# A change to a kernel

A Trainium2 kernel in raw Bass. Each change is traced through the code before it is run; then its result is given, and at the end why.

## The inputs

From the reference program:

~~~python
kernel_name = 'mk_early_fusion_embed_d1_tok_img1024_r4_8ea54d'
~~~

The reference program's inputs, by name, type and shape:

~~~text
x: float32 [8, 3, 224, 224]
x_txt: int32 [8, 512]
L0_tok_W1: float32 [768, 256]
L0_tok_b1: float32 [256]
L0_tok_W2: float32 [256, 256]
L0_tok_b2: float32 [256]
L0_txt_emb_table: float32 [64, 179]
L0_txt_proj_w: float32 [77, 2112]
L0_txt_proj_b: float32 [77]
L0_txt_window: float32 [64]
L0_attn_W_in: float32 [256, 768]
L0_attn_b_in: float32 [768]
L0_attn_short_w: float32 [768, 3]
L0_attn_short_b: float32 [768]
L0_attn_W1: float32 [3, 64]
L0_attn_b1: float32 [64]
L0_attn_f1: float32 [64]
L0_attn_W2: float32 [64, 64]
L0_attn_b2: float32 [64]
L0_attn_f2: float32 [64]
L0_attn_W3: float32 [64, 256]
L0_attn_b3: float32 [256]
L0_attn_filter_bias: float32 [256]
L0_attn_W_out: float32 [256, 256]
L0_attn_b_out: float32 [256]
L0_ffn_ln_gamma: float32 [256]
L0_ffn_ln_beta: float32 [256]
L0_ffn_fc1_q: int32 [256, 1024]
L0_ffn_fc1_scales: float32 [2, 1024]
L0_ffn_fc1_bias: float32 [1024]
L0_ffn_fc2_q: int32 [1024, 256]
L0_ffn_fc2_scales: float32 [8, 256]
L0_ffn_fc2_bias: float32 [256]
~~~

## The kernel

This version passes the check below. Parts that the changes do not touch are left out, as marked.

~~~python
from contextlib import ExitStack
import numpy as np
import concourse.bass as bass
from concourse import mybir
F32 = mybir.dt.float32
F32R = mybir.dt.float32r
I32 = mybir.dt.int32
ALU = mybir.AluOpType
ACT = mybir.ActivationFunctionType
B = 8
NPATCH = 196
NTXT = 512
L = NPATCH + NTXT
D = 256
KP = 768
WID = 3 * D
HID = 64
FF = 1024
V = 64
DEMB = 179
DST = D - DEMB
NF = 64
FR = 1 + NTXT // NF
KF = NF // 2 + 1
T = 118
NT = L // T
NQ = 3
BL = L // NQ
ND = 2 * BL
# ... lines 30 to 35 stand in the diff
def bc(ap, axis, n):
    ap = ap.unsqueeze(axis)
    shape = list(ap.shape)
    shape[axis] = n
    return ap.broadcast_to(shape)
class Semaphores:
# ... lines 42 to 47 stand in the diff
        self.loads_q1 = sem("loads_q1")
        self.loads_q2 = sem("loads_q2")
        self.rows_in = sem("rows_in")
        self.xp_in = sem("xp_in")
# ... lines 52 to 54 left out
        self.window_done = sem("window_done")
        self.onehot_frames = sem("onehot_frames")
        self.stft = sem("stft")
        self.squares = sem("squares")
        self.sums = sem("sums")
        self.roots = sem("roots")
        self.mags = sem("mags")
        self.enc_ready = sem("enc_ready")
        self.enc_done = sem("enc_done")
        self.fil_ready = sem("fil_ready")
        self.fil_steps = sem("fil_steps")
        self.angle_steps = sem("angle_steps")
        self.reduced = sem("reduced")
        self.sin_done = sem("sin_done")
# ... lines 69 to 72 left out
        self.kf_steps = sem("kf_steps")
# ... lines 74 to 77 left out
        self.fc1_raw = sem("fc1_raw")
        self.fc1_bias = sem("fc1_bias")
        self.fc1_fold = sem("fc1_fold")
        self.deq = sem("deq")
        self.gbias_done = sem("gbias_done")
        self.pwr_const = sem("pwr_const")
        self.h1_ready = sem("h1_ready")
        self.h1_done = sem("h1_done")
# ... lines 86 to 88 left out
        self.hb_done = sem("hb_done")
# ... lines 90 to 120 left out
        self.res_done = sem("res_done")
# ... lines 122 to 128 left out
def program(nc, a, out):
    with ExitStack() as ctx:
        def sb(name, shape, dt=F32):
            return ctx.enter_context(nc.sbuf_tensor(name, shape, dt))
# ... lines 133 to 160 stand in the diff
        h1t = sb("h1t", [128, 2, 2 * T])
        oht = sb("oht", [RB, L], F32R)
        h_all = sb("h", [128, NT * D])
        ln = sb("ln", [T, NT, D])
        xt = sb("xt", [128, 2, 2, L + 2], F32R)
        uc_all = sb("uc", [128, 6 * L])
        vt = sb("vt", [T, 2, 2, NQ, D], F32R)
        vf_all = sb("vf", [128, 4 * NQ * D])
        xf_all = sb("xf", [128, 4 * NQ * D])
        h2 = sb("h2", [T, NT, D])
        res = sb("res", [T, NT, D])
        zt = sb("zt", [128, 2, 2, L], F32R)
        at = sb("at", [128, 8, L])
        st = sb("st", [T, NT, 6])
        dif = sb("dif", [T, NT, 2])
        mv1 = sb("mv1", [T, NT, 2])
        va1 = sb("va1", [T, NT])
        rs1 = sb("rs1", [T, NT])
# ... lines 179 to 184 stand in the diff
        vf = vf_all[0:T, :].rearrange("p (j r q c) -> p j r q c", j=2, r=2, q=NQ)
        ob = vf_all[0:T, 0:NT * D].rearrange("p (t c) -> p t c", t=NT)
        yt = vf_all[:, NT * D:NT * D + 2 * L].rearrange("p (h t) -> p h t", h=2)
        ta = h2[:, :, :].rearrange("p (r q) c -> p r q c", r=2)
# ... lines 189 to 202 stand in the diff
        scale = at_all[:, 2 * FF:4 * FF]
        idf = ids[:, 0:FR * B]
        sqv = uc_all[:, 0:36 * 2 * KF].rearrange("p (g k) -> p g k", g=36)
# ... lines 206 to 238 stand in the diff
        @block.sync
        def _(sp):
# ... lines 241 to 256 stand in the diff
            sp.dma_start(scale, a["fc1_scales"].partition_broadcast(128)).then_inc(s.loads_q1, 16)
            sp.wait_ge(s.enc_done, 2)
            for bb in range(4):
                sp.dma_start(rowe[:, bb::4, :],
                             enc[FR * bb:FR * bb + FR, :, :]).then_inc(s.rows_in, 16)
            sp.wait_ge(s.fc1_split, 2)
            sp.dma_start(quant, a["fc2_q"]).then_inc(s.loads_q2, 16)
            sp.dma_start(scale, a["fc2_scales"].partition_broadcast(128)).then_inc(s.loads_q2, 16)
            def step(i, front, back):
                if back:
                    c = i - 1
                    for j in range(3):
                        sp.wait_ge(s.ob_done, 3 * c + j + 1)
                        sp.dma_start(out_v[c, :, 2 * j:2 * j + 2, :] if isinstance(c, int)
                                     else out_v[bass.ds(c, 1), :, 2 * j:2 * j + 2, :].rearrange("b p t c -> (b p) t c"),
                                     ob[:, 2 * j:2 * j + 2, :]).then_inc(s.out_done, 16)
            def prefetch(i):
                sp.wait_ge(s.h1_ready, 2 * i + 2)
# ... lines 275 to 277 left out
                sp.wait_ge(s.onehot_done, 3 * i + 1)
# ... lines 279 to 288 left out
        def _(pe):
            mm = nc.tensor.matmul
# ... lines 291 to 304 left out
            def patches_up(i):
                pe.wait_ge(s.xp_in, 16 * i + 16)
                for m in range(2):
                    for k in range(KP // 128):
                        o = mm(bk[:, 0, m * NPATCH:(m + 1) * NPATCH], w1[:, k, m * 128:(m + 1) * 128], xp[:, k, :],
                               start=(k == 0), stop=(k == KP // 128 - 1))
                    o.then_inc(s.h1_ready, 1)
            def rows(i):
                pe.wait_ge(s.onehot_done, 3 * i + 3)
                pe.wait_ge(s.h2_done, 3 * i)
                for t in range(NT):
                    dst = bk[0:T, 1 + t // 2, (t % 2) * D:(t % 2 + 1) * D]
# ... lines 317 to 352 left out
            def turn_v(i):
                for q in range(NQ):
                    pe.wait_ge(s.v_done, 2 * i + 1 + (q > 0))
                    pe.wait_ge(s.u_done, 12 * i + 9 + q)
                    for r in range(2):
# ... lines 358 to 364 stand in the diff
                    pe.wait_ge(s.vf_done, 6 * i + 5)
                pe.wait_ge(s.pw_done, 28 * i + 14 * j + 14)
                for q in range(NQ):
                    for k in range(2):
                        for f in (2 * j, 2 * j + 1):
                            o = mm(bk[:, q, k * BL:(k + 1) * BL], xf[:, f // 2, f % 2, q, k * 128:(k + 1) * 128],
# ... lines 371 to 411 left out
            def step(i, front, back):
# ... lines 413 to 449 left out
                if back:
                    down(c, 5, 6)
            def spectrum_v(i, j):
                pe.wait_ge(s.vt_done, 3 * i + 3)
# ... lines 454 to 516 stand in the diff
                step(i, True, True)
            step(B, False, True)
        @block.scalar
        def _(act):
            A = nc.scalar.activation
            def spectrum_out(n, bank, done):
                j, part = n // 3, n % 3
                bank = bk[0:T, bank, :].rearrange("p (x c) -> p x c", x=2)
# ... lines 525 to 530 stand in the diff
                  ).then_inc(s.sin_done, 1)
            def patches(i):
                act.wait_ge(s.h_ready, 3 * i)
                act.wait_ge(s.h1_ready, 2 * i + 2)
                for m in range(2):
                    A(h1t[:, m, 0:NPATCH], bk[:, 0, m * NPATCH:(m + 1) * NPATCH], ACT.Silu, bias=b1[:, m:m + 1]
                      ).then_inc(s.h1_done, 1)
            def rows(i):
                act.wait_ge(s.h2_done, 3 * i)
                for j in range(3):
                    act.wait_ge(s.h_ready, 3 * i + j + 1)
                    A(h[:, 2 * j:2 * j + 2, :], bk[0:T, 1 + j, :], ACT.Copy).then_inc(s.h_done, 1)
            def xt_high(i):
                act.wait_ge(s.u_ready, 12 * i)
                for j in range(3):
                    act.wait_ge(s.xt_ready, 3 * i + j + 1)
                    A(xt[:, 0, :, 2 + j * BL:2 + (j + 1) * BL],
                      bk[:, j, 0:2 * BL].rearrange("p (k t) -> p k t", k=2), ACT.Copy).then_inc(s.xt_hi, 1)
            def last_tap(i):
                act.wait_ge(s.y_done, 6 * i)
                for u in range(12):
                    ch, m = u // 6, (4, 5, 2, 3, 0, 1)[u % 6]
                    act.wait_ge(s.u_ready, 12 * i + u + 1)
                    A(uc[:, m, ch * CH:(ch + 1) * CH], bk[:, (3 + u) % 4, 2:CH + 2], ACT.Identity,
                      scale=gate[:, m, 3:4], bias=gbias[:, m, 0:1]).then_inc(s.u_first, 1)
# ... lines 556 to 561 left out
            def spectrum_v(i, j, rows_out):
                if j == 0:
                    act.wait_ge(s.pw_done, 28 * i)
                    act.wait_ge(s.o_ready, 3 * i)
                    act.wait_ge(s.out_done, rows_out)
# ... lines 567 to 588 stand in the diff
                spectrum_out(n, 4 + n % 4, s.kraw_done)
            rows(0)
            xt_high(0)
            act.wait_ge(s.gbias_done, 6)
            last_tap(0)
            vt_high(0)
            act.wait_ge(s.kf_steps, 12)
            spectrum_v(0, 0, 0)
            spectrum_v(0, 1, 0)
            def silu(c, lo, hi):
                for u in range(lo, hi):
                    ch, m = u // 8, u % 8
                    act.wait_ge(s.f1_ready, 16 * c + u + 1)
                    A(at[:, m, ch * CH:(ch + 1) * CH], bk[:, 4 + (3 + u) % 4, 0:CH], ACT.Silu,
                      bias=fb1[:, m:m + 1]).then_inc(s.f1_done, 1)
            def zt_high(c):
                act.wait_ge(s.f1_ready, 16 * c)
                for j in range(3):
                    act.wait_ge(s.zt_ready, 3 * c + j + 1)
                    A(zt[:, 0, :, j * BL:(j + 1) * BL], bk[:, 4 + j, 0:2 * BL].rearrange("p (k t) -> p k t", k=2),
                      ACT.Copy).then_inc(s.zt_hi, 1)
            def step(i, front, back):
# ... lines 611 to 638 left out
            act.wait_ge(s.fc1_fold, 3)
            step(1, True, True)
            with act.Fori(2, B) as i:
                step(i, True, True)
            step(B, False, True)
# ... lines 644 to 665 stand in the diff
                if c >= 2:
                    dve.wait_ge(s.sin_done, c - 1)
                v.tensor_scalar(x, bk[0:HID, 4 + c, 0:CH], ffreq[:, c // 2:c // 2 + 1], None, ALU.mult
                                ).then_inc(s.fil_steps, 1)
                dve.wait_ge(s.fil_steps, 3 * c + 1)
                v.tensor_scalar(n, x, 1.0 / (2.0 * np.pi), MAGIC, ALU.mult, ALU.add).then_inc(s.fil_steps, 1)
                dve.wait_ge(s.fil_steps, 3 * c + 2)
                v.tensor_scalar(n, n, MAGIC, None, ALU.subtract).then_inc(s.fil_steps, 1)
                dve.wait_ge(s.fil_steps, 3 * c + 3)
                for p in range(2):
                    v.scalar_tensor_tensor(out=x, in0=n, scalar=-SIN_C[p], in1=x, op0=ALU.mult, op1=ALU.add
                                           ).then_inc(s.angle_steps, 1)
                    dve.wait_ge(s.angle_steps, 3 * c + p + 1)
                v.scalar_tensor_tensor(out=x, in0=n, scalar=-SIN_C[2], in1=x, op0=ALU.mult, op1=ALU.add
                                       ).then_inc(s.angle_steps, 1)
# ... lines 681 to 710 stand in the diff
            v.tensor_tensor(gbias[:, :, 0:1], gbias[:, :, 1:2], G(3), ALU.add).then_inc(s.gbias_done, 1)
            dve.wait_ge(s.gbias_done, 2)
            v.tensor_tensor(gbias[:, :, 0:1], gbias[:, :, 0:1], G(0), ALU.mult).then_inc(s.gbias_done, 1)
            v.tensor_tensor(gbias[:, :, 1:2], gbias[:, :, 1:2], G(0), ALU.mult).then_inc(s.gbias_done, 1)
            dve.wait_ge(s.gbias_done, 4)
# ... lines 716 to 722 stand in the diff
                    re, im = vf[:, j, 0], vf[:, j, 1]
                    v.tensor_copy(kf[:, j, 0, 0, :], re[:, 0, :]).then_inc(s.kf_steps, 1)
                    v.tensor_copy(kf[:, j, 0, 1, :], im[:, 0, :]).then_inc(s.kf_steps, 1)
                    for d in (1, 2):
                        v.scalar_tensor_tensor(out=kf[:, j, d, 0, :], in0=im[:, d - 1, :], scalar=sgn[:, 1:2],
                                               in1=re[:, d, :], op0=ALU.mult, op1=ALU.add).then_inc(s.kf_steps, 1)
                        v.scalar_tensor_tensor(out=kf[:, j, d, 1, :], in0=re[:, d - 1, :], scalar=sgn[:, 0:1],
                                               in1=im[:, d, :], op0=ALU.mult, op1=ALU.add).then_inc(s.kf_steps, 1)
            def onehot(i):
                dve.wait_ge(s.ids_in, 16 * i + 16)
                dve.wait_ge(s.h_ready, 3 * i)
                v.tensor_scalar(oht[0:V, NPATCH:L], ids, iotap[:, 0:1], None, ALU.is_equal
                                ).then_inc(s.onehot_done, 1)
                src = rowe[:, i, :] if isinstance(i, int) else \
                    rowe[:, bass.ds(i, 1), :].rearrange("p b c -> p (b c)")
                split(rowb[V:V + FR, 0, DEMB:D], rowb[V:V + FR, 1, DEMB:D], src, s.onehot_done, 3 * i + 1)
            def moments(i, mv, rows_done, mv_done):
                dve.wait_ge(rows_done, 6 * i + 6)
                v.tensor_tensor(mv[:, :, 0], st[:, :, 1], st[:, :, 4], ALU.add).then_inc(mv_done, 1)
                v.tensor_tensor(dif[:, :, 0], st[:, :, 1], st[:, :, 4], ALU.subtract).then_inc(mv_done, 1)
                v.tensor_tensor(dif[:, :, 1], st[:, :, 2], st[:, :, 5], ALU.add).then_inc(mv_done, 1)
                dve.wait_ge(mv_done, 6 * i + 3)
                v.tensor_scalar(mv[:, :, 0], mv[:, :, 0], 0.5, None, ALU.mult).then_inc(mv_done, 1)
                v.scalar_tensor_tensor(out=dif[:, :, 0], in0=dif[:, :, 0], scalar=0.25, in1=dif[:, :, 0],
                                       op0=ALU.mult, op1=ALU.mult).then_inc(mv_done, 1)
# ... lines 748 to 763 left out
            def norm1(i):
                for t in range(NT):
                    dve.wait_ge(s.h_done, 3 * i + t // 2 + 1)
                    v.bn_stats(st[:, t, :], h[:, t, :]).then_inc(s.st1_done, 1)
                moments(i, mv1, s.st1_done, s.mv1_done)
                v.tensor_scalar(va1[:], mv1[:, :, 1], EPS, None, ALU.add).then_inc(s.va1_done, 1)
            def apply1(i):
                dve.wait_ge(s.rs1_done, i + 1)
                dve.wait_ge(s.zt_ready, 3 * i)
                dve.wait_ge(s.ln2_done, 6 * i)
                for t in range(NT):
                    v.tensor_scalar(ln[:, t, :], h[:, t, :], mv1[:, t, 0:1], rs1[:, t:t + 1],
                                    ALU.subtract, ALU.mult).then_inc(s.ln1_done, 1)
            def xt_low(i):
                for j in range(3):
                    dve.wait_ge(s.xt_hi, 3 * i + j + 1)
                    cols = slice(2 + j * BL, 2 + (j + 1) * BL)
                    v.tensor_tensor(xt[:, 1, :, cols], bk[:, j, 0:2 * BL].rearrange("p (k t) -> p k t", k=2),
                                    xt[:, 0, :, cols].bitcast(F32), ALU.subtract).then_inc(s.xt_done, 1)
            def zt_low(c):
                for j in range(3):
                    dve.wait_ge(s.zt_hi, 3 * c + j + 1)
                    cols = slice(j * BL, (j + 1) * BL)
                    v.tensor_tensor(zt[:, 1, :, cols], bk[:, 4 + j, 0:2 * BL].rearrange("p (k t) -> p k t", k=2),
                                    zt[:, 0, :, cols].bitcast(F32), ALU.subtract).then_inc(s.zt_done, 1)
            def vt_low(i):
                for q in range(NQ):
                    dve.wait_ge(s.vt_hi, 3 * i + q + 1)
                    v.tensor_tensor(vt[:, 1, :, q, :], bk[0:T, (3 + q) % 4, :].rearrange("p (r c) -> p r c", r=2),
                                    vt[:, 0, :, q, :].bitcast(F32), ALU.subtract).then_inc(s.vt_done, 1)
            def taps(i):
                for u in range(12):
                    ch, m = u // 6, (4, 5, 2, 3, 0, 1)[u % 6]
                    dst = uc[:, m, ch * CH:(ch + 1) * CH]
                    dve.wait_ge(s.u_first, 12 * i + u + 1)
                    v.scalar_tensor_tensor(out=dst, in0=bk[:, (3 + u) % 4, 1:CH + 1], scalar=gate[:, m, 2:3],
                                           in1=dst, op0=ALU.mult, op1=ALU.add).then_inc(s.u_tap1, 1)
                    dve.wait_ge(s.u_tap1, 12 * i + u + 1)
                    v.scalar_tensor_tensor(out=dst, in0=bk[:, (3 + u) % 4, 0:CH], scalar=gate[:, m, 1:2],
                                           in1=dst, op0=ALU.mult, op1=ALU.add).then_inc(s.u_done, 1)
                    if u == 5:
                        dve.wait_ge(s.u_done, 12 * i + 6)
                        v.tensor_tensor(uc[:, :, 0:2], uc[:, :, 0:2], gbias[:, :, 1:3], ALU.subtract
                                        ).then_inc(s.u_edge, 1)
            def product(i, j):
# ... lines 809 to 856 left out
            def residual(i):
                for j in range(3):
# ... lines 859 to 862 left out
                    v.tensor_tensor(h2[:, 2 * j:2 * j + 2, :], bk[0:T, (3 + j) % 4, :].rearrange(
                        "p (t c) -> p t c", t=2), h[:, 2 * j:2 * j + 2, :], ALU.add).then_inc(s.h2_done, 1)
                    dve.wait_ge(s.h2_done, 3 * i + j + 1)
                    for t in (2 * j, 2 * j + 1):
                        v.bn_stats(st[:, t, :], h2[:, t, :]).then_inc(s.st2_done, 1)
            def step(i, front, back):
                c = i - 1
                if front:
                    onehot(i)
                if back:
                    apply2(c)
                    zt_low(c)
                if front:
                    norm1(i)
                    apply1(i)
                    xt_low(i)
                    taps(i)
                    vt_low(i)
                    product(i, 0)
                    product(i, 1)
                if back:
                    finish(c, 0, 2)
                if front:
                    gate_y(i)
                    residual(i)
# ... lines 888 to 919 stand in the diff
            step(B, False, True)
# ... lines 921 to 926 stand in the diff
            g.tensor_tensor(win[:, 1], win_raw, win[:, 0].bitcast(F32), ALU.subtract).then_inc(s.win_split, 1)
            pool.wait_ge(s.pwr_const, 2)
            pool.wait_ge(s.loads_mats, MATS)
            def step(i, front, back):
                c = i - 1
                if back:
# ... lines 933 to 938 left out
                    for t in range(NT):
                        g.tensor_scalar(res[:, t, :], h2[:, t, :], mv2[:, t, 0:1], rs2[:, 0, t:t + 1],
                                        ALU.subtract, ALU.mult).then_inc(s.r_done, 1)
                if front:
                    pool.wait_ge(s.va1_done, i + 1)
                    g.tensor_tensor(rs1[:], va1[:], mhalf[:], ALU.pow).then_inc(s.rs1_done, 1)
                if back:
# ... lines 946 to 966 stand in the diff
            step(B, False, True)
def constants():
    f64 = np.float64
    n = np.arange(NF, dtype=f64)
    k = np.arange(KF, dtype=f64)
    w = 2.0 * np.pi * n[:, None] * k[None, :] / NF
    stft = np.concatenate([np.cos(w), -np.sin(w)], axis=1)
    t = np.arange(L, dtype=np.float32) / np.float32(L - 1)
    phase = np.float32(1e-4) * (np.float32(2.0 * np.pi) * np.arange(L, dtype=np.float32) / np.float32(L))
    features = np.stack([t, np.cos(phase), -np.sin(phase), np.ones_like(t)])[:, ::-1]
    delta = np.abs(np.linspace(np.log(0.01) / 0.3, np.log(0.01) / 1.5, D).astype(np.float32))
    decay = np.exp(-t[:, None] * delta[None, :])[::-1].reshape(NT, T, D).transpose(1, 0, 2)
# ... lines 979 to 981 left out
    dft = fwd.transpose(2, 1, 3, 0, 4).reshape(T, 8 * T)
    inv = np.stack([np.cos(th), -np.sin(th)], axis=0) * (2.0 / ND)
    idft = inv.reshape(2, BL, 2, T).transpose(3, 2, 0, 1).reshape(T, 4, BL)
# ... lines 985 to 989 left out
    rows = np.zeros((FR + 2, L), np.float32)
    cols = NPATCH + np.arange(NTXT)
    np.add.at(rows, (i0, cols), np.float32(1.0) - wt)
    np.add.at(rows, (i1, cols), wt)
    rows[FR, NPATCH:] = 1.0
    rows[FR + 1, :NPATCH] = 1.0
# ... lines 996 to 1004 stand in the diff
    frames = i["x_txt"][:, pos].transpose(1, 0, 2).reshape(NF, 2, 4 * FR).transpose(0, 2, 1).reshape(NF, B * FR)
    tiles = lambda w, k=128: w.reshape(w.shape[0] // k, k, w.shape[1]).transpose(1, 0, 2)
# ... lines 1007 to 1032 stand in the diff
    out = nc.dram_tensor("out", (B, L, D), F32, kind="ExternalOutput").ap()
    program(nc, aps, out)
    r = run_bass_kernel_spmd(nc, [arrays], core_ids=[0])
    return r.results[0]["out"]
~~~

## The check

Each version is built for the chip and then run in the instruction-level simulator with its race detector on. The run must end, and the outputs must be finite and agree with the reference within bounds. A version can fail by a data race, a semaphore race, a deadlock, NaN or inf, wrong values, a read of memory that it has not written, or a refusal by the build. The simulator fills memory that was never written with NaN and refuses most reads of bytes that still belong to an earlier tile.

## Change 1, to the kernel above

~~~diff
--- before.py
+++ after.py
@@ -30,6 +30,7 @@
 CH = L // 2
 RB = V + FR + 2
 EPS = 1e-5
+SMALL = dict(ident=128, b1=2, fbias=2, gamma=2, beta=2, fb1=8, gate=30, signs=2, iota_col=1)
 MAGIC = 1.5 * 2.0 ** 23
 SIN_C = (6.28125, 0.0019350051879882812, 3.019916e-07)
 PARTS = ((0, 0), (0, 1), (1, 0))
@@ -42,6 +43,8 @@
     def __init__(self, sem):
         self.loads_text = sem("loads_text")
         self.loads_filter = sem("loads_filter")
+        self.loads_spectrum = sem("loads_spectrum")
+        self.loads_proj = sem("loads_proj")
         self.loads_mats = sem("loads_mats")
         self.loads_up = sem("loads_up")
         self.loads_raw = sem("loads_raw")
@@ -133,28 +136,19 @@
         def sem(name):
             return ctx.enter_context(nc.semaphore(name))
         bk = ctx.enter_context(nc.psum_tensor("banks", [128, 8, 512], F32))
-        ident = sb("ident", [128, 128])
+        small = sb("small", [128, sum(SMALL.values())])
         w1 = sb("w1", [128, KP // 128, D])
-        b1 = sb("b1", [128, 2])
         w2 = sb("w2", [128, 2, D])
         win = sb("win", [128, 2, 2, WID], F32R)
-        gate = sb("gate", [128, 6, 5])
         gbias = sb("gbias", [128, 6, 3])
-        fbias = sb("fbias", [128, 2])
         wout = sb("wout", [128, 2, D])
-        bout = sb("bout", [T, D])
-        gamma = sb("gamma", [128, 2])
-        beta = sb("beta", [128, 2])
+        biases = sb("biases", [T, 2, D])
         fc1 = sb("fc1", [128, 2, 2, FF], F32R)
-        fb1 = sb("fb1", [128, 8])
         fc2 = sb("fc2", [128, 8, D])
-        fb2 = sb("fb2", [T, D])
         dft = sb("dft", [T, 2, 2, 4, T], F32R)
         idft = sb("idft", [T, 4, BL])
-        sgn = sb("sgn", [T, 2])
         kf = sb("kf", [T, 2, NQ, 2, D])
         rowb = sb("rowb", [RB, 2, D], F32R)
-        iotap = sb("iotap", [V, 1])
         mhalf = sb("mhalf", [T, NT])
         xp = sb("xp", [128, KP // 128, NPATCH])
         ids_all = sb("ids", [V + FR, B * DST])
@@ -179,6 +173,15 @@
         mv2 = sb("mv2", [T, NT, 2])
         va2 = sb("va2", [T, 2, NT])
         rs2 = sb("rs2", [T, 2, NT])
+        at_column, view = 0, {}
+        for name, width in SMALL.items():
+            view[name] = small[:, at_column:at_column + width]
+            at_column += width
+        ident, b1, fbias, gamma, beta, fb1 = (view[n] for n in ("ident", "b1", "fbias", "gamma", "beta", "fb1"))
+        gate = view["gate"].rearrange("p (m n) -> p m n", m=6)
+        sgn = view["signs"][0:T, :]
+        iotap = view["iota_col"][0:V, :]
+        bout, fb2 = biases[:, 0, :], biases[:, 1, :]
         ids = ids_all[0:V, 0:NTXT].bitcast(I32)
         rowe = ids_all[V:V + FR, :].rearrange("p (b c) -> p b c", b=B)
         h = h_all[0:T, :].rearrange("p (t c) -> p t c", t=NT)
@@ -189,14 +192,15 @@
         tb = ln[:, :, :].rearrange("p (r q) c -> p r q c", r=2)
         uc = uc_all[:, :].rearrange("p (m t) -> p m t", m=6)
         xf = xf_all[0:T, :].rearrange("p (j r q c) -> p j r q c", j=2, r=2, q=NQ)
-        dftw = sb("dftw", [NF, 2 * KF])
-        wnd = sb("wnd", [NF, 1])
-        iotar = ids_all[0:V, NTXT:NTXT + V]
-        fw1 = h2[:, :, :].rearrange("p t c -> p (t c)")[0:4, L:L + HID]
-        fw2 = h2[:, :, :].rearrange("p t c -> p (t c)")[0:HID + 1, L + HID:L + 2 * HID]
-        fw3 = ln[0:HID + 1, 1, :]
-        ffreq = sb("ffreq", [HID, 2])
-        enc = ln[0:36, :, :].rearrange("p t c -> p (t c)")[:, 0:2 * DST].rearrange("p (g o) -> p g o", g=2)
+        frame_consts = sb("frame_consts", [NF, V + 2 * KF + 1])
+        iotar, dftw = frame_consts[:, 0:V], frame_consts[:, V:V + 2 * KF]
+        wnd = frame_consts[:, V + 2 * KF:V + 2 * KF + 1]
+        ln_all = ln[:, :, :].rearrange("p t c -> p (t c)")
+        enc = ln_all[0:36, 0:2 * DST].rearrange("p (g o) -> p g o", g=2)
+        hidden = ln_all[0:HID + 1, 2 * DST:2 * DST + HID + D + 2]
+        fw2, fw3, ffreq = hidden[:, 0:HID], hidden[:, HID:HID + D], hidden[0:HID, HID + D:HID + D + 2]
+        first = h2[0:4, :, :].rearrange("p t c -> p (t c)")[:, 0:L + HID]
+        pet, fw1 = first[:, 0:L], first[:, L:L + HID]
         at_all = at[:, :, :].rearrange("p a t -> p (a t)")
         ohf = at_all[0:NF, 0:FR * B * V].rearrange("p (f v) -> p f v", v=V)
         quant = at_all[:, 0:2 * FF].bitcast(I32)
@@ -206,33 +210,29 @@
         mag = h_all[:, 0:36 * KF].rearrange("p (g k) -> p g k", g=36)
         root, inv = sqv[:, :, 0:KF], sqv[:, :, KF:2 * KF]
         proj = xf_all[:, 0:KF * DST].rearrange("p (k o) -> p k o", k=KF)
-        pet = h2[0:4, :, :].rearrange("p t c -> p (t c)")[:, 0:L]
         fh1 = uc_all[0:HID + 1, 36 * 2 * KF:36 * 2 * KF + L]
         fh2 = uc_all[0:HID + 1, 36 * 2 * KF + L:36 * 2 * KF + 2 * L]
         ang = vf_all[0:HID, 0:L].rearrange("p (c t) -> p c t", c=2)
         turns = vf_all[0:HID, L:2 * L].rearrange("p (c t) -> p c t", c=2)
         win_raw = vf_all[:, 2 * WID:4 * WID].rearrange("p (k n) -> p k n", k=2)
-        dft_raw = ln[:, :, :].rearrange("p t c -> p (t c)")[:, 2 * D:2 * D + 8 * T]
+        dft_raw = ln_all[:, 2 * D:2 * D + 8 * T]
         row_raw = at_all[0:RB, FR * B * V:FR * B * V + D]
         oht_raw = at_all[V:RB, FR * B * V + D:FR * B * V + D + L]
         fc1_raw = scale.rearrange("p (k n) -> p k n", k=2)
         decay = res[:, :, :]
         krt = h2[:, :, :].rearrange("p (r q) c -> p r q c", r=2)
-        text_loads = [(idf, a["ids_frames"]), (iotar, a["iota_row"]), (dftw[:], a["stft_mat"]),
-                      (wnd[:], a["window"]), (iotap[:], a["iota_col"]), (ident[:], a["ident"]),
-                      (proj[0:V], a["proj"]), (proj[V:2 * V], a["proj"])]
-        filter_loads = [(pet, a["features"]), (fw1[0:3, :], a["L0_attn_W1"]), (fw1[3:4, :], a["f_b1"]),
-                        (ffreq[:, 0:1], a["f_f1"]), (ffreq[:, 1:2], a["f_f2"]),
-                        (fw2[0:HID, :], a["L0_attn_W2"]), (fw2[HID:HID + 1, :], a["f_b2"]),
-                        (fw3[0:HID, :], a["L0_attn_W3"]), (fw3[HID:HID + 1, :], a["f_b3"]),
-                        (decay, a["decay"]), (dft_raw, a["dft"]), (sgn[:], a["signs"])]
-        up_loads = [(w1[:], a["w1"]), (b1[:], a["b1"]), (w2[:], a["w2"]), (win_raw, a["win"])]
-        mat_loads = [(gate[:], a["gate"]), (fbias[:], a["fbias"]), (idft[:], a["idft"]), (wout[:], a["wout"]),
-                     (bout[:], a["bout"].partition_broadcast(T)), (gamma[:], a["gamma"]), (beta[:], a["beta"]),
-                     (fb1[:], a["fb1"]), (fb2[:], a["fb2"].partition_broadcast(T))]
-        TEXT, FILTER = 16 * len(text_loads), 16 * len(filter_loads)
-        UP, MATS = 16 * len(up_loads), 16 * len(mat_loads)
-        RAW = 16 * 4
+        text_loads = [(idf, a["ids_frames"]), (frame_consts[:], a["frame_consts"])]
+        filter_loads = [(first, a["filter_first"]), (hidden, a["filter_hidden"])]
+        spectrum_loads = [(dft_raw, a["dft"]), (decay, a["decay"])]
+        up_loads = [(small[:], a["small"]), (w1[:], a["w1"]), (w2[:], a["w2"]), (win_raw, a["win"])]
+        proj_loads = [(proj[0:V], a["proj"]), (proj[V:2 * V], a["proj"])]
+        raw_loads = [(row_raw, a["rows"]), (oht_raw, a["interp"])]
+        mat_loads = [(idft[:], a["idft"]), (wout[:], a["wout"]),
+                     (biases[:].rearrange("p a c -> p (a c)"), a["biases"].partition_broadcast(T))]
+        TEXT, FILTER, SPECTRUM = 16 * len(text_loads), 16 * len(filter_loads), 16 * len(spectrum_loads)
+        UP, PROJ = 16 * len(up_loads), 16 * len(proj_loads)
+        RAW, MATS = 16 * len(raw_loads), 16 * len(mat_loads)
+        PARTS_K = 3
         s = Semaphores(sem)
         block = ctx.enter_context(nc.Block())
         out_v = out.rearrange("b (t p) c -> b p t c", p=T)
@@ -241,16 +241,17 @@
             for dst, src in text_loads:
                 sp.dma_start(dst, src).then_inc(s.loads_text, 16)
             sp.dma_start(xp[:], a["x"][0]).then_inc(s.xp_in, 16)
-            for dst, src in up_loads:
+            for dst, src in up_loads[0:2]:
                 sp.dma_start(dst, src).then_inc(s.loads_up, 16)
-            sp.wait_ge(s.memsets, 1)
-            sp.dma_start(row_raw[0:V, 0:DEMB], a["table"]).then_inc(s.loads_raw, 16)
-            sp.dma_start(row_raw[V + FR:V + FR + 1, DEMB:D], a["proj_bias"]).then_inc(s.loads_raw, 16)
-            sp.dma_start(row_raw[V + FR + 1:RB, :], a["tok_bias"]).then_inc(s.loads_raw, 16)
-            sp.dma_start(oht_raw, a["interp"]).then_inc(s.loads_raw, 16)
+            for dst, src in proj_loads:
+                sp.dma_start(dst, src).then_inc(s.loads_proj, 16)
+            for dst, src in raw_loads:
+                sp.dma_start(dst, src).then_inc(s.loads_raw, 16)
+            for dst, src in up_loads[2:4]:
+                sp.dma_start(dst, src).then_inc(s.loads_up, 16)
             for dst, src in mat_loads:
                 sp.dma_start(dst, src).then_inc(s.loads_mats, 16)
-            sp.wait_ge(s.onehot_frames, 1)
+            sp.wait_ge(s.onehot_frames, 3)
             sp.dma_start(ids, a["ids"][0]).then_inc(s.ids_in, 16)
             sp.wait_ge(s.stft, 6)
             sp.dma_start(quant, a["fc1_q"]).then_inc(s.loads_q1, 16)
@@ -358,7 +359,7 @@
                         for k in range(2):
                             t = 2 * q + r
                             o = nc.tensor.transpose(bk[0:T, (3 + q) % 4, r * D + k * 128:r * D + (k + 1) * 128],
-                                                    uc[:, 4 + k, t * T:(t + 1) * T], ident[:])
+                                                    uc[:, 4 + k, t * T:(t + 1) * T], ident)
                     o.then_inc(s.vt_ready, 1)
             def inverse(i, j):
                 if j == 0:
@@ -454,63 +455,65 @@
                 pe.wait_ge(s.u_done, 12 * i + 12)
                 spectrum(s.vf_ready, s.vf_done, i, j, lambda n: (2 + n) % 4)
             pe.wait_ge(s.loads_filter, FILTER)
-            pe.wait_ge(s.memsets, 7)
+            pe.wait_ge(s.memsets, 5)
             for c in range(2):
                 mm(bk[0:HID, 4 + c, 0:CH], fw1, pet[:, c * CH:(c + 1) * CH], start=True, stop=True
                    ).then_inc(s.fil_ready, 1)
-            pe.wait_ge(s.loads_up, UP)
-            patches_up(0)
-            for c in range(2):
-                pe.wait_ge(s.sin_done, c + 1)
-                mm(bk[0:HID, 6 + c, 0:CH], fw2, fh1[:, c * CH:(c + 1) * CH], start=True, stop=True
-                   ).then_inc(s.fil_ready, 1)
-            pe.wait_ge(s.onehot_frames, 1)
             pe.wait_ge(s.window_done, 1)
-            pe.wait_ge(s.h1_done, 2)
             for g in range(6):
-                if g == 4:
-                    pe.wait_ge(s.fil_steps, 10)
-                if g == 5:
-                    pe.wait_ge(s.squares, 1)
+                pe.wait_ge(s.onehot_frames, 1 + g // 2)
+                if g >= 4:
+                    pe.wait_ge(s.fil_steps, 3 * g - 11)
                 for j in range(6):
                     jj = 6 * g + j
-                    o = mm(bk[:, (0, 1, 2, 3, 7, 0)[g], j * 2 * KF:(j + 1) * 2 * KF],
-                           at_all[0:NF, jj * 128:(jj + 1) * 128], dftw[:], start=True, stop=True)
+                    o = mm(bk[:, g, j * 2 * KF:(j + 1) * 2 * KF],
+                           at_all[0:NF, jj * 128:(jj + 1) * 128], dftw, start=True, stop=True)
                 o.then_inc(s.stft, 1)
+                if g in (2, 3):
+                    c = g - 2
+                    pe.wait_ge(s.sin_done, c + 1)
+                    mm(bk[0:HID, 6 + c, 0:CH], fw2, fh1[:, c * CH:(c + 1) * CH], start=True, stop=True
+                       ).then_inc(s.fil_ready, 1)
+            pe.wait_ge(s.loads_up, UP)
+            pe.wait_ge(s.squares, 1)
+            patches_up(0)
+            pe.wait_ge(s.squares, 6)
             for t in range(NT):
                 pe.wait_ge(s.sin_done, 3 + t // 3)
                 mm(bk[0:T, 4 + t // 2, (t % 2) * D:(t % 2 + 1) * D], fh2[:, t * T:(t + 1) * T], fw3,
                    start=True, stop=True).then_inc(s.kt_ready, 1)
-            pe.wait_ge(s.mags, 4)
+            pe.wait_ge(s.loads_proj, PROJ)
             for k in range(KF):
+                pe.wait_ge(s.mags, 4 * (k * PARTS_K // KF + 1))
                 for g in range(2):
-                    o = mm(bk[0:36, g, 0:DST], mag[V * g:V * g + V, :, k], proj[V * g:V * g + V, k, :],
+                    o = mm(bk[0:36, 2 + g, 0:DST], mag[V * g:V * g + V, :, k], proj[V * g:V * g + V, k, :],
                            start=(k == 0), stop=(k == KF - 1))
                     if k == KF - 1:
                         o.then_inc(s.enc_ready, 1)
+            pe.wait_ge(s.fc1_raw, 1)
+            pe.wait_ge(s.h1_done, 2)
+            for m in range(8):
+                for k in range(2):
+                    o = mm(bk[:, 0, m:m + 1], fc1_raw[:, k, m * 128:(m + 1) * 128], beta[:, k:k + 1],
+                           start=(k == 0), stop=(k == 1))
+            o.then_inc(s.fc1_bias, 1)
             pe.wait_ge(s.kt_done, 9)
             for j in range(2):
                 spectrum(s.kraw_ready, s.kraw_done, 0, j, lambda n: 4 + n % 4)
             pe.wait_ge(s.enc_done, 2)
             rows(0)
+            pe.wait_ge(s.fc1_fold, 3)
             turn_front(0)
             pe.wait_ge(s.win_split, 2)
             gates(0)
             turn_v(0)
             spectrum_v(0, 0)
             spectrum_v(0, 1)
-            pe.wait_ge(s.fc1_raw, 1)
             pe.wait_ge(s.loads_mats, MATS)
-            for m in range(8):
-                for k in range(2):
-                    o = mm(bk[:, 7, m:m + 1], fc1_raw[:, k, m * 128:(m + 1) * 128], beta[:, k:k + 1],
-                           start=(k == 0), stop=(k == 1))
-            o.then_inc(s.fc1_bias, 1)
             inverse(0, 0)
             inverse(0, 1)
             output(0)
             pe.wait_ge(s.fc1_split, 2)
-            pe.wait_ge(s.fc1_fold, 3)
             pe.wait_ge(s.deq, 1)
             step(1, True, True)
             with pe.Fori(2, B) as i:
@@ -525,6 +528,8 @@
                 A(vf[:, j, part, 0:2, :] if part < 2 else vf[:, j, :, 2, :], bank, ACT.Copy).then_inc(done, 1)
             for dst, src in filter_loads:
                 act.dma_start(dst, src).then_inc(s.loads_filter, 16)
+            for dst, src in spectrum_loads:
+                act.dma_start(dst, src).then_inc(s.loads_spectrum, 16)
             def sine(c):
                 act.wait_ge(s.reduced, c + 1)
                 A((fh1 if c < 2 else fh2)[0:HID, (c % 2) * CH:(c % 2 + 1) * CH], ang[:, c % 2, :], ACT.Sin
@@ -567,22 +572,28 @@
                 for n in range(3 * j, 3 * j + 3):
                     act.wait_ge(s.vf_ready, 6 * i + n + 1)
                     spectrum_out(n, (2 + n) % 4, s.vf_done)
-            act.wait_ge(s.loads_filter, FILTER)
+            def square(g):
+                act.wait_ge(s.stft, g + 1)
+                A(sqv[:, 6 * g:6 * g + 6, :], bk[:, g, 0:12 * KF].rearrange("p (g k) -> p g k", g=6), ACT.Square
+                  ).then_inc(s.squares, 1)
+            act.wait_ge(s.memsets, 5)
             sine(0)
             sine(1)
+            square(0)
+            square(1)
+            square(2)
+            sine(2)
+            square(3)
+            sine(3)
+            square(4)
+            square(5)
+            act.wait_ge(s.sums, 1)
+            A(root, mag, ACT.Sqrt).then_inc(s.roots, 1)
             act.wait_ge(s.loads_up, UP)
             patches(0)
-            sine(2)
-            sine(3)
-            for g in range(6):
-                act.wait_ge(s.stft, g + 1)
-                A(sqv[:, 6 * g:6 * g + 6, :], bk[:, (0, 1, 2, 3, 7, 0)[g], 0:12 * KF].rearrange("p (g k) -> p g k", g=6),
-                  ACT.Square).then_inc(s.squares, 1)
-            act.wait_ge(s.sums, 1)
-            A(root, mag, ACT.Sqrt).then_inc(s.roots, 1)
             act.wait_ge(s.enc_ready, 2)
             for g in range(2):
-                A(enc[:, g, :], bk[0:36, g, 0:DST], ACT.Copy).then_inc(s.enc_done, 1)
+                A(enc[:, g, :], bk[0:36, 2 + g, 0:DST], ACT.Copy).then_inc(s.enc_done, 1)
             act.wait_ge(s.win_split, 2)
             for n in range(6):
                 act.wait_ge(s.kraw_ready, n + 1)
@@ -644,22 +655,21 @@
         @block.vector
         def _(dve):
             v = nc.vector
-            v.memset(row_raw, 0.0).then_inc(s.memsets, 1)
-            v.memset(oht[:].bitcast(F32), 0.0).then_inc(s.memsets, 1)
+            v.memset(uc_all[HID:HID + 1, 36 * 2 * KF:36 * 2 * KF + 2 * L], 1.0).then_inc(s.memsets, 1)
             v.memset(h1t[:, :, NPATCH:2 * T], 0.0).then_inc(s.memsets, 1)
             for p in range(2):
                 v.memset(xt[:, p, :, 0:2].bitcast(F32), 0.0).then_inc(s.memsets, 1)
-            v.memset(fh1, 1.0).then_inc(s.memsets, 1)
-            v.memset(fh2, 1.0).then_inc(s.memsets, 1)
             def split(hi, lo, src, done, n):
                 v.tensor_copy(hi, src).then_inc(done, 1)
                 dve.wait_ge(done, n + 1)
                 v.tensor_tensor(lo, src, hi.bitcast(F32), ALU.subtract).then_inc(done, 1)
             dve.wait_ge(s.loads_text, TEXT)
-            v.tensor_tensor(ohf, bc(idf, 2, V), bc(iotar, 1, FR * B), ALU.is_equal).then_inc(s.onehot_frames, 1)
-            v.tensor_scalar(dftw[:], dftw[:], wnd[:, 0:1], None, ALU.mult).then_inc(s.window_done, 1)
+            v.tensor_scalar(dftw, dftw, wnd, None, ALU.mult).then_inc(s.window_done, 1)
+            third = FR * B // 3
+            for p in range(3):
+                v.tensor_tensor(ohf[:, p * third:(p + 1) * third, :], bc(idf[:, p * third:(p + 1) * third], 2, V),
+                                bc(iotar, 1, third), ALU.is_equal).then_inc(s.onehot_frames, 1)
             dve.wait_ge(s.loads_filter, FILTER)
-            dve.wait_ge(s.memsets, 7)
             for c in range(4):
                 dve.wait_ge(s.fil_ready, c + 1)
                 x, n = ang[:, c % 2, :], turns[:, c % 2, :]
@@ -681,30 +691,34 @@
                 dve.wait_ge(s.angle_steps, 3 * c + 3)
                 v.tensor_scalar(x, x, float(np.float32(3.1415925)), -float(np.float32(3.1415925)), ALU.min, ALU.max
                                 ).then_inc(s.reduced, 1)
+            dve.wait_ge(s.loads_spectrum, SPECTRUM)
             split(dft[:, 0].rearrange("p r f m -> p (r f m)"), dft[:, 1].rearrange("p r f m -> p (r f m)"), dft_raw,
                   s.dft_split, 0)
             dve.wait_ge(s.loads_raw, RAW)
+            dve.wait_ge(s.memsets, 5)
             split(rowb[:, 0, :], rowb[:, 1, :], row_raw, s.rows_split, 0)
             v.tensor_copy(oht[V:RB, :], oht_raw).then_inc(s.rows_split, 1)
             dve.wait_ge(s.squares, 6)
             v.tensor_tensor(mag, sqv[:, :, 0:KF], sqv[:, :, KF:2 * KF], ALU.add).then_inc(s.sums, 1)
             dve.wait_ge(s.roots, 1)
-            v.tensor_scalar(inv, root, 1e-30, None, ALU.max).then_inc(s.mags, 1)
-            dve.wait_ge(s.mags, 1)
-            v.reciprocal(inv, inv).then_inc(s.mags, 1)
-            dve.wait_ge(s.mags, 2)
-            v.scalar_tensor_tensor(out=inv, in0=mag, scalar=0.5, in1=inv, op0=ALU.mult, op1=ALU.mult
-                                   ).then_inc(s.mags, 1)
-            dve.wait_ge(s.mags, 3)
-            v.scalar_tensor_tensor(out=mag, in0=root, scalar=0.5, in1=inv, op0=ALU.mult, op1=ALU.add
-                                   ).then_inc(s.mags, 1)
+            for p in range(PARTS_K):
+                ks = slice(-(-p * KF // PARTS_K), -(-(p + 1) * KF // PARTS_K))
+                v.tensor_scalar(inv[:, :, ks], root[:, :, ks], 1e-30, None, ALU.max).then_inc(s.mags, 1)
+                dve.wait_ge(s.mags, 4 * p + 1)
+                v.reciprocal(inv[:, :, ks], inv[:, :, ks]).then_inc(s.mags, 1)
+                dve.wait_ge(s.mags, 4 * p + 2)
+                v.scalar_tensor_tensor(out=inv[:, :, ks], in0=mag[:, :, ks], scalar=0.5, in1=inv[:, :, ks],
+                                       op0=ALU.mult, op1=ALU.mult).then_inc(s.mags, 1)
+                dve.wait_ge(s.mags, 4 * p + 3)
+                v.scalar_tensor_tensor(out=mag[:, :, ks], in0=root[:, :, ks], scalar=0.5, in1=inv[:, :, ks],
+                                       op0=ALU.mult, op1=ALU.add).then_inc(s.mags, 1)
             for j in range(3):
                 dve.wait_ge(s.kt_ready, 2 * j + 2)
                 v.tensor_tensor(krt[:, :, j, :], bk[0:T, 4 + j, :].rearrange("p (r c) -> p r c", r=2),
                                 decay[:, 2 * j:2 * j + 2, :], ALU.mult).then_inc(s.kt_done, 1)
                 dve.wait_ge(s.kt_done, 3 * j + 1)
                 split(vt[:, 0, :, j, :], vt[:, 1, :, j, :], krt[:, :, j, :], s.kt_done, 3 * j + 1)
-            dve.wait_ge(s.loads_mats, MATS)
+            dve.wait_ge(s.loads_up, UP)
             G = lambda n: gate[:, :, n:n + 1]
             v.tensor_tensor(gbias[:, :, 1:2], G(1), G(2), ALU.add).then_inc(s.gbias_done, 1)
             dve.wait_ge(s.gbias_done, 1)
@@ -716,7 +730,8 @@
             v.tensor_tensor(gbias[:, :, 0:1], gbias[:, :, 0:1], G(4), ALU.add).then_inc(s.gbias_done, 1)
             v.tensor_tensor(gbias[:, :, 2:3], G(1), G(0), ALU.mult).then_inc(s.gbias_done, 1)
             v.memset(mhalf[:], -0.5).then_inc(s.pwr_const, 1)
-            v.tensor_scalar(fb2[:], fb2[:], 0.5, None, ALU.mult).then_inc(s.pwr_const, 1)
+            dve.wait_ge(s.loads_mats, MATS)
+            v.tensor_scalar(fb2, fb2, 0.5, None, ALU.mult).then_inc(s.pwr_const, 1)
             def filter_spectrum():
                 dve.wait_ge(s.kraw_done, 6)
                 for j in range(2):
@@ -888,32 +903,32 @@
                     norm2(i)
                 if back:
                     finish(c, 2, 3)
-            dve.wait_ge(s.rows_in, 16 * 4)
-            onehot(0)
-            norm1(0)
-            apply1(0)
-            xt_low(0)
-            dve.wait_ge(s.gbias_done, 6)
-            taps(0)
-            filter_spectrum()
-            vt_low(0)
             dve.wait_ge(s.loads_q1, 32)
             v.scalar_tensor_tensor(out=scale, in0=quant, scalar=-128.0, in1=scale, op0=ALU.add, op1=ALU.mult
                                    ).then_inc(s.fc1_raw, 1)
-            dve.wait_ge(s.kf_steps, 12)
-            product(0, 0)
-            product(0, 1)
             dve.wait_ge(s.fc1_bias, 1)
             for k in range(2):
                 v.tensor_scalar(fc1_raw[:, k, :], fc1_raw[:, k, :], gamma[:, k:k + 1], None, ALU.mult
                                 ).then_inc(s.fc1_fold, 1)
-            v.tensor_tensor(fb1[:], bk[:, 7, 0:8], fb1[:], ALU.add).then_inc(s.fc1_fold, 1)
+            v.tensor_tensor(fb1, bk[:, 0, 0:8], fb1, ALU.add).then_inc(s.fc1_fold, 1)
+            dve.wait_ge(s.rows_in, 16 * 4)
+            onehot(0)
+            filter_spectrum()
+            norm1(0)
+            apply1(0)
+            xt_low(0)
+            dve.wait_ge(s.loads_q2, 32)
+            v.scalar_tensor_tensor(out=fc2[:, :, :].rearrange("p a n -> p (a n)"), in0=quant, scalar=-128.0,
+                                   in1=scale, op0=ALU.add, op1=ALU.mult).then_inc(s.deq, 1)
+            dve.wait_ge(s.gbias_done, 6)
+            taps(0)
+            vt_low(0)
+            dve.wait_ge(s.kf_steps, 12)
+            product(0, 0)
+            product(0, 1)
             gate_y(0)
             residual(0)
             norm2(0)
-            dve.wait_ge(s.loads_q2, 32)
-            v.scalar_tensor_tensor(out=fc2[:, :, :].rearrange("p a n -> p (a n)"), in0=quant, scalar=-128.0,
-                                   in1=scale, op0=ALU.add, op1=ALU.mult).then_inc(s.deq, 1)
             step(1, True, True)
             with dve.Fori(2, B) as i:
                 step(i, True, True)
@@ -921,6 +936,7 @@
         @block.gpsimd
         def _(pool):
             g = nc.gpsimd
+            g.memset(oht[:].bitcast(F32), 0.0).then_inc(s.memsets, 1)
             pool.wait_ge(s.loads_up, UP)
             g.tensor_copy(win[:, 0], win_raw).then_inc(s.win_split, 1)
             pool.wait_ge(s.win_split, 1)
@@ -946,21 +962,21 @@
                     pool.wait_ge(s.r_done, 6 * i)
                     g.tensor_tensor(res[:], res[:], h2[:], ALU.add).then_inc(s.rb_done, 1)
                     pool.wait_ge(s.rb_done, i)
-                    g.tensor_tensor(res[:], res[:], bc(fb2[:], 1, NT), ALU.add).then_inc(s.res_done, 1)
+                    g.tensor_tensor(res[:], res[:], bc(fb2, 1, NT), ALU.add).then_inc(s.res_done, 1)
                 if front:
                     pool.wait_ge(s.ln1_done, 6 * i + 6)
-                    g.tensor_tensor(h, h, bc(bout[:], 1, NT), ALU.add).then_inc(s.hb_done, 1)
+                    g.tensor_tensor(h, h, bc(bout, 1, NT), ALU.add).then_inc(s.hb_done, 1)
                     for ch in range(2):
                         pool.wait_ge(s.u_done, 12 * i + 6 * ch + 4)
                         pool.wait_ge(s.u_edge, i + 1)
                         vv = uc[:, 4:6, ch * CH:(ch + 1) * CH]
                         g.tensor_tensor(vv, vv, uc[:, 2:4, ch * CH:(ch + 1) * CH], ALU.mult
                                         ).then_inc(s.v_done, 1)
-            step(0, True, False)
             pool.wait_ge(s.fc1_fold, 2)
             g.tensor_copy(fc1[:, 0], fc1_raw).then_inc(s.fc1_split, 1)
             pool.wait_ge(s.fc1_split, 1)
             g.tensor_tensor(fc1[:, 1], fc1_raw, fc1[:, 0].bitcast(F32), ALU.subtract).then_inc(s.fc1_split, 1)
+            step(0, True, False)
             step(1, True, True)
             with pool.Fori(2, B) as i:
                 step(i, True, True)
@@ -996,9 +1012,10 @@
     c = dict(stft_mat=stft, features=features, decay=decay, dft=dft, idft=idft,
              signs=np.stack([sg, -sg], axis=1), interp=rows, ident=np.eye(128),
              iota_row=np.tile(np.arange(V), (NF, 1)), iota_col=np.arange(V)[:, None])
-    return {k: np.ascontiguousarray(v, dtype=np.float32) for k, v in c.items()}
+    return {k: np.asarray(v, dtype=np.float32) for k, v in c.items()}
 def layout(i):
     x = i["x"].reshape(B, 3, 14, 16, 14, 16).transpose(0, 1, 3, 5, 2, 4).reshape(B, KP // 128, 128, NPATCH)
+    c = constants()
     pos = np.arange(FR)[None, :] * NF + np.arange(NF)[:, None] - NF // 2
     pos = np.abs(pos)
     pos = np.where(pos >= NTXT, 2 * (NTXT - 1) - pos, pos)
@@ -1007,26 +1024,33 @@
     cols = lambda v: v.reshape(-1, 128).T
     gate = np.stack([cols(i["L0_attn_b_in"]), *(cols(i["L0_attn_short_w"][:, t]) for t in range(3)),
                      cols(i["L0_attn_short_b"])], axis=2)
+    rows = np.zeros((RB, D), np.float32)
+    rows[0:V, 0:DEMB] = i["L0_txt_emb_table"]
+    rows[V + FR, DEMB:] = i["L0_txt_proj_b"]
+    rows[V + FR + 1] = i["L0_tok_b2"]
+    small = dict(c, b1=cols(i["L0_tok_b1"]), fbias=cols(i["L0_attn_filter_bias"]), gate=gate.reshape(128, -1),
+                 gamma=cols(i["L0_ffn_ln_gamma"]), beta=cols(i["L0_ffn_ln_beta"]), fb1=cols(i["L0_ffn_fc1_bias"]))
+    small = [np.pad(small[n], ((0, 128 - small[n].shape[0]), (0, 0))) for n in SMALL]
+    freqs = np.pad(np.stack([i["L0_attn_f1"], i["L0_attn_f2"]], axis=1), ((0, 1), (0, 0)))
     o = dict(
         x=x.transpose(0, 2, 1, 3), ids=np.repeat(i["x_txt"][:, None, :], V, axis=1), ids_frames=frames,
-        window=i["L0_txt_window"][:, None], proj=i["L0_txt_proj_w"].reshape(DST, KF, V).transpose(2, 1, 0),
-        table=i["L0_txt_emb_table"], proj_bias=i["L0_txt_proj_b"][None, :],
-        tok_bias=i["L0_tok_b2"][None, :],
-        w1=tiles(i["L0_tok_W1"]), b1=cols(i["L0_tok_b1"]), w2=tiles(i["L0_tok_W2"]),
-        win=tiles(i["L0_attn_W_in"]), gate=gate, fbias=cols(i["L0_attn_filter_bias"]),
-        wout=tiles(i["L0_attn_W_out"]), bout=i["L0_attn_b_out"], gamma=cols(i["L0_ffn_ln_gamma"]),
-        beta=cols(i["L0_ffn_ln_beta"]), fb1=cols(i["L0_ffn_fc1_bias"]), fb2=i["L0_ffn_fc2_bias"],
+        frame_consts=np.concatenate([c["iota_row"], c["stft_mat"], i["L0_txt_window"][:, None]], axis=1),
+        filter_first=np.concatenate([c["features"], np.vstack([i["L0_attn_W1"], i["L0_attn_b1"]])], axis=1),
+        filter_hidden=np.concatenate([np.vstack([i["L0_attn_W2"], i["L0_attn_b2"]]),
+                                      np.vstack([i["L0_attn_W3"], i["L0_attn_b3"]]), freqs], axis=1),
+        dft=c["dft"], decay=c["decay"], interp=c["interp"], idft=c["idft"],
+        small=np.concatenate(small, axis=1), rows=rows,
+        proj=i["L0_txt_proj_w"].reshape(DST, KF, V).transpose(2, 1, 0),
+        w1=tiles(i["L0_tok_W1"]), w2=tiles(i["L0_tok_W2"]), win=tiles(i["L0_attn_W_in"]),
+        wout=tiles(i["L0_attn_W_out"]), biases=np.concatenate([i["L0_attn_b_out"], i["L0_ffn_fc2_bias"]]),
         fc1_q=tiles(i["L0_ffn_fc1_q"]).reshape(128, -1), fc2_q=tiles(i["L0_ffn_fc2_q"]).reshape(128, -1),
-        fc1_scales=i["L0_ffn_fc1_scales"].reshape(-1), fc2_scales=i["L0_ffn_fc2_scales"].reshape(-1),
-        L0_attn_W1=i["L0_attn_W1"], L0_attn_W2=i["L0_attn_W2"], L0_attn_W3=i["L0_attn_W3"],
-        f_b1=i["L0_attn_b1"][None, :], f_b2=i["L0_attn_b2"][None, :], f_b3=i["L0_attn_b3"][None, :],
-        f_f1=i["L0_attn_f1"][:, None], f_f2=i["L0_attn_f2"][:, None])
+        fc1_scales=i["L0_ffn_fc1_scales"].reshape(-1), fc2_scales=i["L0_ffn_fc2_scales"].reshape(-1))
     return {k: np.ascontiguousarray(v) for k, v in o.items()}
 def kernel(**inputs):
     import concourse.bacc as bacc
     from concourse.bass_utils import run_bass_kernel_spmd
     nc = bacc.Bacc("TRN2", target_bir_lowering=False, num_devices=1)
-    data = {**layout({k: np.asarray(v) for k, v in inputs.items()}), **constants()}
+    data = layout({k: np.asarray(v) for k, v in inputs.items()})
     arrays = {"in_" + k: v for k, v in data.items()}
     aps = {k: nc.dram_tensor("in_" + k, v.shape, mybir.dt.from_np(v.dtype), kind="ExternalInput").ap()
            for k, v in data.items()}
~~~

### Trace

1. Hunks in order.
- Constants and semaphores: `SMALL`, `loads_spectrum`, `loads_proj`.
- Buffers: `small`, `biases` and `frame_consts` replace many little tensors. `hidden` now lies in `ln`, `first` in `h2`.
- Loads: packed lists. SP issues `rows` whole and waits `onehot_frames` 3. ACT issues the spectrum loads.
- PE prologue: STFT in banks 0..5, filter matmuls interleaved, patches later, kt in 4..6, enc in 2 and 3, fc1 bias in bank 0.
- ACT: `square(g)` and `sine(c)` interleaved, patches later.
- DVE: smaller memsets, one-hot in thirds, `mags` in three parts, fc1 work before `onehot(0)`, deq before `taps(0)`.
- Pool: memset of `oht`; fc1 split before `step(0)`.
- Host: packed arrays.

2. SBUF space, in bytes per partition.
- small 708, w1 6144, w2 2048, win 12288, gbias 72, wout 2048, biases 2048, fc1 16384, fc2 8192, dft 7552, idft 3776, kf 12288, rowb 2048, mhalf 24, xp 4704, ids 2464: 82788.
- h1t 1888, oht 2832, h 6144, ln 6144, xt 11360, uc 16992, vt, vf and xf 36864, h2 and res 12288, zt 11328, at 22656: 128496, running 211284.
- Statistics tensors 432, frame_consts 524: 212240. Rounding each tensor up to 32 gives 212448.
- The Trainium skill's SBUF page leaves about 208 KiB, about 212,800, after the descriptor scratch. The margin is about 400, against about 450 before under the same rounding. It fits, narrowly.

3. Do the aliases overlap? In `ln_all`, enc is 0:154, hidden 154:476 and dft_raw 512:1456, all disjoint. `first` is 772 columns of `h2`, which has 1536. In `at_all`, ohf is 0:4608, row_raw 4608:4864, oht_raw 4864:5572 of 5664. `ids` covers partitions 0:64 and `rowe` 64:73; iotar no longer shares that tensor. In `vf_all`, ang and turns end at 1416 and win_raw starts at 1536.

4. Packed shapes. `SMALL` sums to 177, and each padded array is 128 by its width; gate is (128,6,5) flattened to 30. frame_consts is 64+66+1 = 131. filter_first is (4, 708+64). filter_hidden is 65 by 64+256+2. rows is (75,256), matching `row_raw`. biases is 512 long, and the destination is (118,512). All match; zero padding leaves nothing unwritten.

5. Are the moved names loaded before their first reads?
- b1: ACT waits `loads_up` before `patches(0)`. ident, beta and w2: PE waits it before `patches_up(0)`.
- gate, gamma, sgn, iotap: DVE waits `loads_up` before `gbias`.
- fb2: `dve.wait_ge(s.loads_mats, MATS)` directly precedes the scaling. bout: Pool waits MATS.
- dft_raw and decay: DVE waits SPECTRUM. proj: PE waits PROJ.

6. Memsets: DVE gives 1+1+2 = 4 and Pool one, so 5 is met only by all. The memset now covers only row 64 of fh1 and fh2. Rows 0:64 are written by sines 0..3: PE waits `sin_done` c+1 for fh1, and 3+t//3 for fh2 (t=2 reads columns 236:354 of the first half, t=3 begins the second at 354). `oht[V:RB]` is copied after DVE's wait for 5. Nothing stays unwritten.

7. One-hot thirds: third = 24 frames, 24*64 = 1536 columns. g=0,1 read columns 0:1536 after `onehot_frames` 1; g=5 reads 3840:4608 after 3. The product `dftw` is guarded by `window_done` 1. SP overwrites ids, which holds idf, only after 3. Quant overwrites ohf only after `stft` 6.

8. PSUM in the prologue.
- Filter c=0,1 use banks 4 and 5. g=4 waits `fil_steps` 1, the DVE read of bank 4; g=5 waits 4, the c=1 read of bank 5. Filter c=2,3 use banks 6 and 7, otherwise idle.
- Patches write bank 0 after `squares` 1, the read of bank 0.
- kt writes 4..6 after `squares` 6; bank 6 is first used at t=4 after `sin_done` 4, past DVE's read for c=2.
- enc writes 2 and 3 after the same `squares` 6.
- fc1 bias writes bank 0 after `h1_done` 2. DVE reads it, and PE waits `fc1_fold` 3 before `turn_front(0)`. `rows(0)` between them uses banks 1..3, and `enc_done` 2 frees 2 and 3.
- kraw uses 4..7 after `kt_done` 9. No bank is shared by two engines at one time.

9. Does the sine and STFT interleave lock? PE: filter 0,1, then g=0,1,2, then waits `sin_done` 1. ACT's `sine(0)` needs `reduced` 1, from DVE after `fil_ready` 1. After g=3, PE needs `sin_done` 2, met likewise. ACT after `square(2)` needs `reduced` 3, from `fil_ready` 3 issued after g=2. `square(3)` needs `stft` 4, which precedes PE's wait for `sin_done` 2, already met. `sine(3)` needs `fil_ready` 4. Squares 4 and 5 follow. No cycle. Reuse of `ang` for c=2 waits `sin_done` 1, for c=3 waits 2.

10. mags: slices 0:11, 11:22, 22:33. PE waits 4*(k*3//33+1): k=0 gives 4, k=11 gives 8, k=32 gives 12. While PE reads k=0..10, DVE writes mag columns 11 and up, interleaved by stride 33 but never the same bytes. Could a detector that works by bounding ranges object? The passing `rowe[:, bb::4, :]` DMAs already write interleaved strips with no order between them, so exact bytes appear to be judged. In-part chains wait 4p+1, 4p+2, 4p+3, each met by the previous DVE increment.

11. The fc1 chain. SP: `stft` 6, then q1. DVE, after kt and gbias: `loads_q1` 32, fc1_raw. PE, after enc and without needing rows: `fc1_raw` 1, `h1_done` 2, bias. DVE folds in place after `fc1_bias`, so both the raw write and PE's reads are finished. Pool waits `fc1_fold` 2, splits twice; SP waits `enc_done` 2 and `fc1_split` 2, then q2. DVE's deq comes after `xt_low(0)`.
- Does DVE reach deq? `filter_spectrum` needs `kraw_done` 6: PE after `kt_done` 9, ACT after `win_split` 2, both earlier.
- `apply1(0)` needs `rs1_done` 1 from Pool's `step(0)`, which sits behind the fc1 split, itself behind `fc1_fold` 2, issued earlier on DVE. No cycle.
- PE needs `fc1_fold` 3 before `turn_front(0)`, issued on DVE before `onehot(0)`, which `rows(0)` needs anyway.
- Pool's `pwr_const` 2 is given before fc1_raw.

12. Old contents against new writers. krt overwrites `first` after `kt_ready`, which follows the filter chain that read it. `apply1` overwrites enc after `rows_in` 64, and hidden after `kt_ready` 6, which covers PE's reads of fw3. ACT's last_tap overwrites sqv after its own enc copy, hence after `mags` 12. Silu overwrites quant and scale only through PE's wait for `deq` 1. q2 overwrites scale after Pool's second split.

13. Operand legality. The memset starts at partition 64; one-hot inputs both start at partition 0; the split of rowe and rowb both at 64. gpsimd touches only SBUF. The 1-column matmuls in bank 0 finish each group before the next start, so cleared bits hurt nothing. The body of `rows` is partly left out and that of `output` wholly; the printed waits of `rows` are unaltered.

14. Weighing. No fault emerges. The narrowest points are the SBUF margin of about 400 bytes and the fc1-bias use of bank 0, closed by `pe.wait_ge(s.h1_done, 2)` before it and `pe.wait_ge(s.fc1_fold, 3)` after it. The riskiest new access is PE's read of mag while DVE writes later columns, closed by `pe.wait_ge(s.mags, 4 * (k * PARTS_K // KF + 1))`. The forecast is that the version passes.

Verdict before the run: it passes the check (chance of passing: 86 in 100).

### Result

The version passed the check.

## Why change 1 passed

A near version failed with a data race:

~~~text
RaceCondition: Serialization hazard (Pool instruction with Q7 core 4 writing SBUF partitions 64-79 then Pool instruction with Q7 core 0 writing SBUF partitions 64-79): the earlier instruction is Pool instruction #5 and engine Pool is only synchronized with Pool instructions through #4 when the current instruction issues; two Q7 cores both reading, or both writing, the same 16 SBUF partitions at the same time can corrupt data and hang the Pool engine (seen on trn2 hardware). Make the Pool engine wait for the earlier instruction's completion before it issues the current one.
Earlier instruction:
[cut]
~~~

From that version to this one:

~~~diff
--- before.py
+++ after.py
@@ -656,4 +656,5 @@
         def _(dve):
             v = nc.vector
+            v.memset(uc_all[HID:HID + 1, 36 * 2 * KF:36 * 2 * KF + 2 * L], 1.0).then_inc(s.memsets, 1)
             v.memset(h1t[:, :, NPATCH:2 * T], 0.0).then_inc(s.memsets, 1)
             for p in range(2):
@@ -937,5 +938,4 @@
             g = nc.gpsimd
             g.memset(oht[:].bitcast(F32), 0.0).then_inc(s.memsets, 1)
-            g.memset(uc_all[HID:HID + 1, 36 * 2 * KF:36 * 2 * KF + 2 * L], 1.0).then_inc(s.memsets, 1)
             pool.wait_ge(s.loads_up, UP)
             g.tensor_copy(win[:, 0], win_raw).then_inc(s.win_split, 1)
~~~

The weak place is the one-row constant for `fh1` and `fh2`. Change 1 replaces two DVE memsets over partitions 0 to 64 with one on `uc_all[HID:HID + 1, ...]`, a one-row view that starts at partition 64. The passing version issues it as `v.memset(uc_all[HID:HID + 1, 36 * 2 * KF:36 * 2 * KF + 2 * L], 1.0)`, on the Vector engine, which has no Q7 cores.

The near version issued it on Pool, directly after `g.memset(oht[:].bitcast(F32), 0.0)` with no wait between. `oht` has 75 partitions from start 0, so core 4 writes 64-79; the one-row memset starts at 64, so core 0 serves that same block. The message says exactly this: core 4, then core 0, both writing partitions 64-79, the earlier not waited for. The instruction listing is cut, but the move of that one memset to DVE is the only difference between the two versions and the hazard is gone with it, so these two Pool lines are the pair.

The deciding rule comes from the message: two cores both writing the same 16 partitions need a wait, even where bytes differ. The GPSIMD page supports part of it: consecutive Pool instructions are no barrier between cores. With the move, Pool's remaining memset is followed by `pool.wait_ge(s.loads_up, UP)` and the copy of `win_raw`, which starts at partition 0, so each core keeps its own block.

On a chip. No chip run of this version is shown, and a pass in the simulator leaves that open.

The trace in hindsight. The forecast was right, but no step examined Pool neighbours for start partitions. Step 6 placed the memsets correctly, "DVE gives 1+1+2 = 4 and Pool one", and step 13 noted "The memset starts at partition 64", yet neither asked which engine makes that start safe. Step 13's "gpsimd touches only SBUF" holds but is not the risk. Recounted and sound: `SMALL` 177, frame_consts 131, mags thresholds 4, 8, 12, one-hot thirds of 24 frames. Step 10 rested on a guess, "exact bytes appear to be judged"; the pass settles that doubt for this simulator only. The pass also settles step 2's narrow space sum. Step 13 rested partly on left-out bodies of `rows` and `output`.

To carry over. When a memset or copy is put on Pool, compare its start partition with the neighbouring Pool instruction's: if different Q7 cores would write, or read, the same 16 partitions, a completion wait or an explicit drain must stand between them, even for different bytes.
